# A change to a kernel

A Trainium2 kernel in raw Bass for eight cores. Each change is traced through the code before it is run; then its result is given, and at the end why.

## The inputs

From the reference program:

~~~python
kernel_name = 'mk_macaron_d1_jaxref_1024_ffc624'
def setup_inputs(seed: int = 0):
    np.random.seed(seed)
    _w = jnp.asarray
    def _L0_attn_setup():
        import jax, jax.numpy as jnp
        import numpy as np
        DIM = 1024
        H = 16
        D = DIM // H
        CS = 64
        SCALE = D ** (-0.5)
        key = jax.random.key(seed)
        k1, k2, k3 = jax.random.split(key, 3)
        B, N = (4, 4096)
        x = jax.random.normal(k1, (B, N, DIM), dtype=jnp.float32)
        W_qkv = jax.random.normal(k2, (DIM, 3 * DIM), dtype=jnp.float32) * DIM ** (-0.5)
        W_out = jax.random.normal(k3, (DIM, DIM), dtype=jnp.float32) * DIM ** (-0.5)
        return {'x': x, 'W_qkv': W_qkv, 'W_out': W_out}
    _L0_attn_in = _L0_attn_setup()
    def _L0_ffn_setup():
        import jax, jax.numpy as jnp
        import numpy as np
        OUT_FEATURES = 512
        IN_FEATURES = 512
        def _unfold_tt(G1, G2):
            W = jnp.einsum('abcd,cefg->abefdg', G1, G2)
            return W.reshape(OUT_FEATURES, IN_FEATURES)
        key = jax.random.key(seed)
        ks = jax.random.split(key, 5)
        std = np.sqrt(2.0 / IN_FEATURES).astype(np.float32)
        x = jax.random.normal(ks[0], (8, 4096, 2 * IN_FEATURES), dtype=jnp.float32)
        G1_R = jax.random.uniform(ks[1], (1, 32, 4, 32), jnp.float32, -std, std)
        G2_R = jax.random.uniform(ks[2], (4, 16, 1, 16), jnp.float32, -std, std)
        G1_I = jax.random.uniform(ks[3], (1, 32, 4, 32), jnp.float32, -std, std)
        G2_I = jax.random.uniform(ks[4], (4, 16, 1, 16), jnp.float32, -std, std)
        bias_real = jnp.zeros((OUT_FEATURES,), jnp.float32)
        bias_imag = jnp.zeros((OUT_FEATURES,), jnp.float32)
        return {'x': x, 'G1_R': G1_R, 'G2_R': G2_R, 'G1_I': G1_I, 'G2_I': G2_I, 'bias_real': bias_real, 'bias_imag': bias_imag}
    _L0_ffn_in = _L0_ffn_setup()
    _d = {
        "L0_attn_x": _L0_attn_in["x"],
        "L0_attn_W_qkv": _L0_attn_in["W_qkv"],
        "L0_attn_W_out": _L0_attn_in["W_out"],
        "L0_ffn_G1_R": _L0_ffn_in["G1_R"],
        "L0_ffn_G2_R": _L0_ffn_in["G2_R"],
        "L0_ffn_G1_I": _L0_ffn_in["G1_I"],
        "L0_ffn_G2_I": _L0_ffn_in["G2_I"],
        "L0_ffn_bias_real": _L0_ffn_in["bias_real"],
        "L0_ffn_bias_imag": _L0_ffn_in["bias_imag"],
    }
    _x0 = _d["L0_attn_x"]
    _d["L0_attn_x"] = jax.random.normal(jax.random.fold_in(jax.random.key(seed), 1), (8, 2048, 1024), dtype=_x0.dtype)
    del _x0
    return _d
~~~

## The kernel

This version passes the check below. Parts that the changes do not touch are left out, as marked.

~~~python
import numpy as np
import concourse.bass as bass
import concourse.mybir as mybir
from concourse.bass_utils import run_bass_kernel_spmd
from concourse.alu_op_type import AluOpType
from contextlib import ExitStack
F32 = mybir.dt.float32
BF16 = mybir.dt.bfloat16
AF = mybir.ActivationFunctionType
AX = mybir.AxisListType
ADD, SUB, MULT, MAX = AluOpType.add, AluOpType.subtract, AluOpType.mult, AluOpType.max
EQ = AluOpType.is_equal
T = 2048
DM = 1024
NT = 16
NB = 4
EPS = 1e-5
SCALE = 0.125
XSLOTS = 14
RING = 6
NS = 4
GS = SCALE / 64.0
GC = 40.0
FFN_A = [("f1", 4), ("f1", 11), ("f1", 14), ("f2", 8)]
FFN_B = [("f1", 5), ("f2", 0), ("f1", 15), ("f2", 9)]
FFN_C = [("f1", 6), ("f2", 1), ("f2", 4), ("f2", 10)]
FFN_E = [("f1", 7), ("f2", 2), ("f2", 5), ("f2", 11)]
FFN_D = [[("f1", 8), ("f1", 9), ("f1", 10)],
# ... lines 29 to 31 left out
FFN_ORDER = [("f1", t) for t in range(NS)]
for _b in range(NB):
    FFN_ORDER += [FFN_A[_b], FFN_B[_b], FFN_C[_b], FFN_E[_b]] + FFN_D[_b]
RING_AT = {d: k for k, d in enumerate(FFN_ORDER)}
PIECES = []
# ... lines 37 to 50 left out
PIECE_AT = {d: n for n, d in enumerate(PIECES)}
BANK, BEFORE, EMPTIED, ADDED = {}, {}, {}, {}
# ... lines 53 to 79 left out
SIDE = [
# ... lines 81 to 85 left out
EARLY = [[], [("n2", 8), ("n2", 9)], [("n2", 12), ("n2", 13)], []]
MID = [[("n2", 4)], [("n2", 10)], [("n2", 14)], []]
LATE = [[("n2", 5), ("n2", 6), ("n2", 7), ("n1", 8), ("n1", 9), ("n1", 10)],
        [("n2", 11), ("n1", 12), ("n1", 13)],
        [("n2", 15), ("n3", 6), ("n3", 7)],
        [("n3", t) for t in range(12, 16)]]
NORMS = [("n1", 0), ("n1", 1), ("n1", 2), ("n2", 0), ("n1", 3), ("n2", 1), ("n2", 2), ("n2", 3)]
for _b in range(NB):
    for _f in sorted(SIDE[_b]):
        NORMS += SIDE[_b][_f]
    NORMS += EARLY[_b] + MID[_b] + LATE[_b]
STAGED = {d: k for k, d in enumerate(NORMS)}
SIDE_ST = [{0: 4, 1: 5, 2: 6, 3: 7}, {0: 11}, {0: 14, 1: 15}, {}]
OUT_ST = [{0: 8, 1: 9, 2: 10}, {4: 12, 5: 13}, {}, {}]
PRO = [("T", 0), ("F", 0), ("T", 1), ("F", 1), ("T", 2), ("L", 0), ("F", 2), ("T", 3), ("L", 1),
       ("F", 3), ("L", 2), ("L", 3)]
TURNS = [d for d in PRO if d[0] != "F"]
TURN_AT = {d: k for k, d in enumerate(TURNS)}
def by_act(which, t):
    return (which == "n1" and t < NS) or (which == "n3" and t >= 12)
BY_POOL = [d for d in NORMS if not by_act(*d)]
SCALED = {d: k + 1 for k, d in enumerate(BY_POOL)}
def by_pe(which, t):
    return (which == "n1" and t < NS) or (which == "n2" and t < 4)
def tr_count(which, t):
    kinds = [w for w in ("n1", "n2", "n3") if not by_pe(w, t)]
    return 16 * (kinds.index(which) + 1)
C_MASK, C_GM, C_BD, C_IND, C_PRE, C_END = 0, 64, 72, 76, 140, 652
G_A, G_M, G_END = 128, 256, 264
class Steps:
    def __init__(self, sem):
        self.sem = sem
        self.n = 0
    def up(self, instr):
        instr.then_inc(self.sem, 1)
        self.n += 1
def build_program():
    nc = bass.Bass("TRN2", target_bir_lowering=False)
    x_in = nc.dram_tensor("x_in", [T, DM], F32, kind="ExternalInput").ap()
    w_qk = nc.dram_tensor("w_qk", [4, 128, 2, 8, 256], F32, kind="ExternalInput").ap()
    w_v = nc.dram_tensor("w_v", [2, 128, 8, 512], F32, kind="ExternalInput").ap()
    w_out = nc.dram_tensor("w_out", [128, 8, DM], F32, kind="ExternalInput").ap()
    gab_in = nc.dram_tensor("gab_in", [128, G_END], F32, kind="ExternalInput").ap()
    bias_in = nc.dram_tensor("bias_in", [128, DM], F32, kind="ExternalInput").ap()
    cst_in = nc.dram_tensor("cst_in", [128, C_END], F32, kind="ExternalInput").ap()
    y_out = nc.dram_tensor("y_out", [T, DM], F32, kind="ExternalOutput").ap()
    with ExitStack() as st:
        def sb(name, shape, dt):
            return st.enter_context(nc.sbuf_tensor(name, shape, dt))
        def sem(name):
            return st.enter_context(nc.semaphore(name))
# ... lines 137 to 140 left out
        wqk = sb("wqk", [128, 2, 8, DM], BF16)
# ... lines 142 to 144 left out
        ln2t = sb("ln2t", [128, 8, 512], BF16)
        qT = sb("qT", [128, 8, 512], BF16)
        kT = sb("kT", [128, 2, 512], BF16)
        v_sb = sb("v_sb", [128, 4, DM], BF16)
        PT = sb("PT", [128, 8, 4, 128], BF16)
        stage = sb("stage", [128, 3, DM], BF16)
        junk = sb("junk", [128, DM], BF16)
        P = sb("P", [128, 3, 512], BF16)
# ... lines 153 to 155 left out
        msig = sb("msig", [128, 512], BF16)
        bd = sb("bd", [128, 256], BF16)
# ... lines 158 to 171 left out
        rstd = sb("rstd", [128, 48], F32)
# ... lines 173 to 185 left out
        D = st.enter_context(nc.psum_tensor("D", [128, 2048], F32))
        SS = st.enter_context(nc.psum_tensor("SS", [128, 1024], F32))
        PVt = st.enter_context(nc.psum_tensor("PVt", [128, 1024], F32))
        w_ps = [D[:, 0:1024], D[:, 1024:2048], SS[:], PVt[:]]
        def turn_ps(what, t):
            ps = (SS, PVt)[t % 2 if what == "T" else 1 - t % 2]
            return ps[:, 0:512].bitcast(BF16).rearrange("p (f t) -> p f t", t=128)
        def sums_ps(t):
            return (SS, PVt)[t % 2][:, 512:1024].rearrange("p (f t) -> p f t", t=128)
        def expand(eng, e0):
            a = gab[:, G_A + e0 * 16:G_A + e0 * 16 + 64].rearrange("p (e j) -> p e j", j=16)
            m = gab[:, G_M:G_END]
            return eng.tensor_tensor(
                ga[:, e0 * 128:e0 * 128 + 512].rearrange("p (e d j) -> p e d j", d=8, j=16),
                a.unsqueeze(2).broadcast_to((128, 4, 8, 16)),
                m.unsqueeze(1).unsqueeze(3).broadcast_to((128, 4, 8, 16)), MULT)
        def bank(d):
            return D[:, BANK[d] * 512:BANK[d] * 512 + 512]
        s_piece, s_smm, s_csum, s_pre = sem("s_piece"), sem("s_smm"), sem("s_csum"), sem("s_pre")
        s_gate, s_pv, s_wmm, s_tp, s_tm = (sem("s_gate"), sem("s_pv"), sem("s_wmm"), sem("s_tp"),
                                            sem("s_tm"))
        s_ev, s_exp, s_gexp, s_aev = sem("s_ev"), sem("s_exp"), sem("s_gexp"), sem("s_aev")
        s_wr, s_te, s_ts, s_rs = sem("s_wr"), sem("s_te"), sem("s_ts"), sem("s_rs")
        s_seed = sem("s_seed")
        s_n = {"n1": sem("s_n1"), "n2": sem("s_n2"), "n3": sem("s_n3")}
        s_wd, s_le, s_sub, s_rc = sem("s_wd"), sem("s_le"), sem("s_sub"), sem("s_rc")
        s_gx = sem("s_gx")
        s_add = sem("s_add")
        s_st = {"n1": sem("s_st1"), "n2": sem("s_st2"), "n3": sem("s_st3")}
# ... lines 215 to 221 left out
        s_pt = [sem(f"s_pt{f}") for f in range(8)]
        s_xl = [sem(f"s_xl{t}") for t in range(NT)]
        s_y = [sem(f"s_y{t}") for t in range(NT)]
        s_wl = [sem(f"s_wl{i}") for i in range(6)]
        s_wo, s_cst, s_bias, s_g = sem("s_wo"), sem("s_cst"), sem("s_bias"), sem("s_g")
        a_step, d_step, g_step = Steps(sem("a_step")), Steps(sem("d_step")), Steps(sem("g_step"))
        XP_AT = {}
        for w0, t0 in NORMS:
            if w0 != "n2" and not by_pe(w0, t0):
                XP_AT["f1" if w0 == "n1" else "f2", t0] = len(XP_AT) + 1
        def xs(t):
            return x_sb[:, t % XSLOTS, :]
        def w_from(r):
            return w_ps[r].rearrange("p (e m) -> p m e", e=8)
        def w_to(w, eh):
            return w[:].rearrange("p k (b e) -> p (k b) e", e=16)[:, :, eh * 8:eh * 8 + 8]
        def wi_at(eh):
            return wi32[:, eh * 1024:eh * 1024 + 1024].rearrange("p (m e) -> p m e", e=8)
        block = st.enter_context(nc.Block())
        @block.tensor
        def _(te):
            def empty_bank(d):
                if BEFORE[d] is not None:
                    how, n = EMPTIED[BEFORE[d]]
                    if how == "e":
                        te.wait_ge(s_ev, n)
                    else:
                        te.wait_ge(s_add, n)
            def ffn_piece(kind, t, what):
                d = (kind, t, what)
                empty_bank(d)
                lhs = lnf[:, RING_AT[kind, t] % RING]
                w, at = {"r": (ws, 4), "i": (wd, 0), "s": (wr, 8)}[what]
                for i in range(4):
                    mm = te.matmul(bank(d), lhs[:, at + i, :], w[:, i, :], start=i == 0, stop=i == 3)
                mm.then_inc(s_piece, 1)
            def ffn_tile(kind, t):
                wait_turned(kind, t)
                ffn_piece(kind, t, "r")
                ffn_piece(kind, t, "i")
                te.wait_ge(s_xp, XP_AT[kind, t])
                ffn_piece(kind, t, "s")
            def wait_turned(kind, t):
                which = "n1" if kind == "f1" else "n3"
                te.wait_ge(s_tr[t], tr_count(which, t))
            def out_tile(t):
                for h in range(2):
                    empty_bank(("w", t, h))
                for i in range(8):
                    for h in range(2):
                        mm = te.matmul(bank(("w", t, h)), attT[:, i, t % 4 * 128:t % 4 * 128 + 128],
                                       wo[:, i, h * 512:h * 512 + 512], start=i == 0, stop=i == 7)
                        if i == 7:
                            mm.then_inc(s_piece, 1)
            def q_piece(b, f):
                d = ("q", b, f)
                empty_bank(d)
                if b == 0 and f % 2 == 0:
                    te.wait_ge(s_wl[f // 2], 16)
                for i in range(8):
                    mm = te.matmul(bank(d), wqk[:, 0, i, f * 128:f * 128 + 128], ln2t[:, i, :],
                                   start=i == 0, stop=i == 7)
                mm.then_inc(s_piece, 1)
            def k_piece(b, f):
                d = ("k", b, f)
                empty_bank(d)
                for i in range(8):
                    mm = te.matmul(bank(d), wqk[:, 1, i, f * 128:f * 128 + 128], ln2t[:, i, :],
                                   start=i == 0, stop=i == 7)
                mm.then_inc(s_piece, 1)
            def v_piece(b, f):
                d = ("v", b, f)
                empty_bank(d)
                if b == 0 and f % 4 == 0:
                    te.wait_ge(s_wl[4 + f // 4], 16)
                half, i4 = f // 4, f % 4
                for i in range(8):
                    mm = te.matmul(bank(d), ln2t[:, i, i4 * 128:i4 * 128 + 128],
                                   wv[:, i, half * 512:half * 512 + 512], start=i == 0, stop=i == 7)
                mm.then_inc(s_piece, 1)
            def scores(b, f):
                u = 8 * b + f
                te.wait_ge(s_ev, EMPTIED["k", b, f][1])
                so = f % 2 * 512
                if u < 2:
                    te.matmul(SS[:, so:so + 512].rearrange("p (c k) -> p c k", k=64), idn[:],
                              maskneg.unsqueeze(1).broadcast_to((128, 8, 64)),
                              start=True, stop=False, skip_group_check=True)
                else:
                    te.wait_ge(s_seed, u - 1)
                for c in range(8):
                    for hp in range(2):
                        rows = slice(hp * 64, hp * 64 + 64)
                        mm = te.matmul(SS[rows, so + c * 64:so + c * 64 + 64],
                                       qT[rows, f, c * 64:c * 64 + 64],
                                       kT[rows, f % 2, c * 64:c * 64 + 64],
                                       start=False, stop=True, skip_group_check=True)
                mm.then_inc(s_smm, 1)
            def gates(b):
                te.wait_ge(s_glh, 4 * b + 4)
                if b > 0:
                    te.wait_ge(s_aev, 4 * b - 1)
                for f in range(8):
                    g = f // 2
                    mm = te.matmul(PVt[32 * g:32 * g + 32, 512:1024], glh[:, f, :],
                                   qT[:, f, :], start=f % 2 == 0, stop=f % 2 == 1,
                                   skip_group_check=True)
                mm.then_inc(s_gate, 1)
            def chunk_sums(b):
                te.wait_ge(s_ev, EMPTIED["v", b, 7][1])
                for i4 in range(4):
                    t = 4 * b + i4
                    for g in range(4):
                        mm = te.matmul(PVt[32 * g:32 * g + 32, 0:256], ind[:, 30 - 2 * t:62 - 2 * t],
                                       v_sb[:, i4, g * 256:g * 256 + 256],
                                       start=i4 == 0, stop=i4 == 3, skip_group_check=True)
                mm.then_inc(s_csum, 1)
            def prefix_sums(b):
                te.wait_ge(s_chv, b + 1)
                te.matmul(PVt[:, 256:512], pre[:, b * 128:b * 128 + 128], chv[:],
                          start=True, stop=True, skip_group_check=True).then_inc(s_pre, 1)
            def pv(b, j):
                ps = (PVt, SS)[j % 2]
                if j == 0:
                    te.wait_ge(s_ms, b + 1)
                    te.wait_ge(s_bd, b + 1)
                elif j == 1:
                    te.wait_ge(s_exp, 8 * b + 8)
                else:
                    te.wait_ge(s_aev, 4 * b + j - 1)
                te.wait_ge(s_pt[2 * j], 16 * (b + 1))
                te.wait_ge(s_pt[2 * j + 1], 16 * (b + 1))
                tok = msig[32 * j:32 * j + 32, :].rearrange("p (c par q) -> p par c q", par=2, q=64)
                for fp in range(2):
                    for par in range(2):
                        te.matmul(ps[:, par * 512 + fp * 256:par * 512 + fp * 256 + 256],
                                  bd[32 * j:32 * j + 32, fp * 128:fp * 128 + 128],
                                  tok[:, par], start=fp == 0, stop=False, skip_group_check=True)
                for fp in range(2):
                    f = 2 * j + fp
                    for c in range(8):
                        par, i4 = c % 2, c // 2
                        col = par * 512 + fp * 256 + i4 * 64
                        for hp in range(2):
                            d = f * 128 + hp * 64
                            mm = te.matmul(
                                ps[hp * 64:hp * 64 + 64, col:col + 64],
                                v_sb[par * 64:par * 64 + 64, i4, d:d + 64],
                                PT[par * 64:par * 64 + 64, f, i4, hp * 64:hp * 64 + 64],
                                start=False, stop=True, skip_group_check=True)
                mm.then_inc(s_pv, 1)
            te.wait_ge(s_g, 16)
            te.wait_ge(s_gx, 1)
            for e in range(8):
                if e == 4:
                    te.wait_ge(s_gy, 1)
                for r in (2, 3, 0, 1):
                    rows = slice(32 * r, 32 * r + 32)
                    mm = te.matmul(w_ps[r][:, e * 128:e * 128 + 128], ga[rows, e * 128:e * 128 + 128],
                                   gb[rows, :], start=True, stop=True, skip_group_check=True)
            mm.then_inc(s_wmm, 1)
            for what, t in PRO:
                if what == "F":
                    te.wait_ge(s_te, t + 1)
                    if t == 0:
                        te.wait_ge(s_wd, 4)
                        te.wait_ge(s_wr, 4)
                    ffn_piece("f1", t, "r")
                    ffn_piece("f1", t, "i")
                    te.wait_ge(s_ts, t + 1)
                    ffn_piece("f1", t, "s")
                    continue
                te.wait_ge(s_n["n1" if what == "T" else "n2"], t + 1)
                if what == "T" and t < 2:
                    te.wait_ge(s_wr, t + 1)
                    te.wait_ge(s_set, 2)
                elif what == "T":
                    te.wait_ge(s_ts, t - 1)
                    if t == 3:
                        te.wait_ge(s_le, 1)
                else:
                    te.wait_ge(s_ts, t + 2 if t < 3 else 3)
                    if t >= 2:
                        te.wait_ge(s_le, t - 1)
                src = stage[:, STAGED["n1" if what == "T" else "n2", t] % 3, :]
                for i in range(8):
                    mm = te.transpose(turn_ps(what, t)[:, i, :], src[:, i * 128:i * 128 + 128], idn[:])
                mm.then_inc(s_tp, 1)
                if what == "T":
                    for i in range(4):
                        for h in range(2):
                            o = h * 512 + i * 128
                            mm = te.matmul(sums_ps(t)[:, i, :], src[:, o:o + 128], idn[:],
                                           start=h == 0, stop=h == 1, skip_group_check=True)
                    mm.then_inc(s_tm, 1)
            for b in range(NB):
                if b == 0:
                    te.wait_ge(s_le, 4)
                    te.wait_ge(s_cst, 16)
                else:
                    for t in range(4 * b, 4 * b + 4):
                        te.wait_ge(s_tr[t], tr_count("n2", t))
                q_piece(b, 0)
                k_piece(b, 0)
                for f in range(1, 8):
                    q_piece(b, f)
                    scores(b, f - 1)
                    k_piece(b, f)
                    if f >= 2:
                        v_piece(b, f - 2)
                scores(b, 7)
# ... lines 433 to 442 left out
                prefix_sums(b)
                ffn_tile(*FFN_B[b])
                pv(b, 0)
                pv(b, 1)
                ffn_tile(*FFN_C[b])
                pv(b, 2)
                pv(b, 3)
                ffn_tile(*FFN_E[b])
                te.wait_ge(s_aev, 4 * b + 4)
                if b == 0:
                    te.wait_ge(s_wo, 32)
# ... lines 454 to 458 left out
        def _(sc):
            sc.preload_act_table_set("natural_log_exp_and_others")
            def column(which, t):
                m = 16 * (int(which[1]) - 1) + t
                return slice(m, m + 1)
            def squares(which, t):
                m = column(which, t)
                sc.wait_ge(s_st[which], t + 1)
                sc.wait_ge(a_step.sem, a_step.n)
                a_step.up(sc.activation(junk[:], xs(t), AF.Square, bias=negm[:, m],
                                        accum_out=ssq[:, m]))
# ... lines 470 to 481 left out
            def normalise(which, t):
                if not by_act(which, t):
                    scale_of(which, t).then_inc(s_rs, 1)
                    return
                m = column(which, t)
                k = STAGED[which, t]
                a_step.up(scale_of(which, t))
                sc.wait_ge(a_step.sem, a_step.n)
                a_step.up(sc.activation(nmr[:, m], negm[:, m], AF.Identity, scale=rstd[:, m]))
                sc.wait_ge(a_step.sem, a_step.n)
                if k >= 3:
                    w0, t0 = NORMS[k - 3]
                    if by_pe(w0, t0):
                        sc.wait_ge(s_tm if w0 == "n1" else s_tp,
                                   t0 + 1 if w0 == "n1" else TURN_AT["L", t0] + 1)
                    else:
                        sc.wait_ge(s_tr[t0], tr_count(w0, t0))
                sc.activation(stage[:, k % 3, :], xs(t), AF.Identity, bias=nmr[:, m],
                              scale=rstd[:, m]).then_inc(s_n[which], 1)
            def turned(t):
                sc.wait_ge(s_tp, TURN_AT["T", t] + 1)
                sc.copy(lnf[:, t % RING, 0:8], turn_ps("T", t)).then_inc(s_te, 1)
                sc.wait_ge(s_tm, t + 1)
                sc.copy(lnf[:, t % RING, 8:12], sums_ps(t)).then_inc(s_ts, 1)
            sc.wait_ge(s_set, 1)
            sc.wait_ge(s_dset, 1)
            sc.wait_ge(s_wmm, 1)
            for eh in range(2):
                sc.mul(wi_at(eh), w_from(2 + eh), 0.5).then_inc(s_wr, 1)
            sc.mul(w_to(wr, 1), w_from(1), 0.5).then_inc(s_wr, 1)
            normalise("n1", 0)
            sc.wait_ge(s_wd, 2)
            sc.mul(w_to(wr, 0), w_from(0), 0.5).then_inc(s_wr, 1)
            turned(0)
            normalise("n1", 1)
            turned(1)
            normalise("n1", 2)
            normalise("n2", 0)
            turned(2)
            normalise("n1", 3)
            normalise("n2", 1)
            turned(3)
            normalise("n2", 2)
            normalise("n2", 3)
            for b in range(NB):
                def exp_unit(f):
                    u = 8 * b + f
                    sc.wait_ge(s_sub, u + 1)
                    if u >= 3:
                        sc.wait_ge(s_pt[(f - 3) % 8], 16 * (b + (f >= 3)))
                    sc.activation(P[:, u % 3, :], SS[:, f % 2 * 512:f % 2 * 512 + 512], AF.Exp,
                                  scale=SCALE).then_inc(s_exp, 1)
                def seed(f):
                    sc.copy(SS[:, f % 2 * 512:f % 2 * 512 + 512].rearrange("p (c k) -> p c k", k=64),
                            maskneg.unsqueeze(1).broadcast_to((128, 8, 64))).then_inc(s_seed, 1)
                def evict_v(f):
                    d = ("v", b, f)
                    sc.wait_ge(s_piece, PIECE_AT[d] + 1)
                    if b > 0:
                        sc.wait_ge(s_pv, 4 * b)
                    half, i4 = f // 4, f % 4
                    sc.copy(v_sb[:, i4, half * 512:half * 512 + 512], bank(d)).then_inc(s_ev, 1)
                for f in range(8):
                    u = 8 * b + f
                    d = ("q", b, f)
                    sc.wait_ge(s_piece, PIECE_AT[d] + 1)
                    sc.copy(qT[:, f, :], bank(d)).then_inc(s_ev, 1)
                    d = ("k", b, f)
                    sc.wait_ge(s_piece, PIECE_AT[d] + 1)
                    if u >= 2:
                        sc.wait_ge(s_smm, u - 1)
                        sc.wait_ge(s_kred, u - 1)
                    sc.copy(kT[:, f % 2, :], bank(d)).then_inc(s_ev, 1)
                    if f >= 1:
                        exp_unit(f - 1)
# ... lines 557 to 575 left out
                def evict_pv(j):
                    sc.wait_ge(s_pv, 4 * b + j + 1)
                    src = (PVt, SS)[j % 2][:].rearrange("p (par c q) -> p c par q", par=2, q=64)
                    dst = attT[:, 2 * j:2 * j + 2, :].rearrange(
                        "p f (c par q) -> p (f c) par q", par=2, q=64)
                    sc.copy(dst, src).then_inc(s_aev, 1)
# ... lines 582 to 596 left out
        def _(v):
            def stats(which, t):
                m = 16 * (int(which[1]) - 1) + t
                o = bn[:, t % 2, :]
                d_step.up(v.bn_stats(o[:, 0:6], xs(t)[:, 0:512]))
                d_step.up(v.bn_stats(o[:, 6:12], xs(t)[:, 512:1024]))
                v.wait_ge(d_step.sem, d_step.n)
                d_step.up(v.bn_aggr(mv[:, m, :], o))
                v.wait_ge(d_step.sem, d_step.n)
                v.tensor_scalar(negm[:, m:m + 1], mv[:, m, 0:1], -1.0, None,
                                MULT).then_inc(s_st[which], 1)
            def stats_in(t):
                v.wait_ge(s_xl[t], 16)
                stats("n1", t)
            def mean_of(which, t):
                m = 16 * (int(which[1]) - 1) + t
                v.wait_ge(s_add, ADDED["f1" if which == "n2" else "w", t])
                v.tensor_scalar(negm[:, m:m + 1], msum[:, m:m + 1], -1.0 / DM, None,
                                MULT).then_inc(s_st[which], 1)
            def add_parts(kind, t):
                if kind == "f1":
                    v.wait_ge(s_b1, t + 1)
                else:
                    v.wait_ge(s_b3, t + 1)
                r, i = (kind, t, "r"), (kind, t, "i")
                if BANK[r] == 3:
                    v.wait_ge(s_piece, PIECE_AT[r] + 1)
                    v.tensor_tensor(xs(t)[:, 0:512], bank(r), xs(t)[:, 0:512], ADD).then_inc(s_add, 1)
                    v.wait_ge(s_piece, PIECE_AT[i] + 1)
                    v.tensor_tensor(xs(t)[:, 512:1024], bank(i), xs(t)[:, 512:1024],
                                    ADD).then_inc(s_add, 1)
                else:
                    v.wait_ge(s_piece, PIECE_AT[i] + 1)
                    ps = D[:, BANK[r] * 512:BANK[r] * 512 + 1024]
                    v.tensor_tensor(xs(t), ps, xs(t), ADD).then_inc(s_add, 1)
            def add_both(kind, t):
                d = (kind, t, "s")
                v.wait_ge(s_piece, PIECE_AT[d] + 1)
                v.wait_ge(s_add, ADDED[kind, t] - 1)
                x2 = xs(t).rearrange("p (h c) -> p h c", h=2)
                both = bank(d).unsqueeze(1).broadcast_to((128, 2, 512))
                if kind == "f1":
                    v.scalar_tensor_tensor(x2, both, 1.0, x2, MULT, ADD,
                                           accum_out=msum[:, 16 + t:17 + t]).then_inc(s_add, 1)
                    mean_of("n2", t)
                else:
                    v.tensor_tensor(x2, both, x2, ADD).then_inc(s_add, 1)
            def add_out(t):
                v.wait_ge(s_piece, PIECE_AT["w", t, 1] + 1)
                v.wait_ge(s_n["n2"], t + 1)
                b0 = BANK["w", t, 0] * 512
                v.scalar_tensor_tensor(xs(t), D[:, b0:b0 + 1024], 1.0, xs(t), MULT, ADD,
                                       accum_out=msum[:, 32 + t:33 + t]).then_inc(s_add, 1)
                mean_of("n3", t)
            def turned(t):
                v.wait_ge(s_tp, TURN_AT["L", t] + 1)
                v.tensor_copy(ln2t[:, :, t * 128:t * 128 + 128],
                              turn_ps("L", t)).then_inc(s_le, 1)
            d_step.up(v.memset(gcl[:, 0:1], GC / GS))
            v.memset(gcl[:, 1:2], GC).then_inc(s_dset, 1)
# ... lines 657 to 667 left out
            for eh in range(2):
                v.wait_ge(s_wr, (1, 3)[eh])
                v.scalar_tensor_tensor(w_to(ws, eh), w_from(eh), -0.5, wi_at(eh),
                                       MULT, SUB).then_inc(s_wd, 1)
                v.scalar_tensor_tensor(w_to(wd, eh), w_from(eh), -0.5, wi_at(eh),
                                       MULT, ADD).then_inc(s_wd, 1)
            stats_in(2)
            add_parts("f1", 0)
            add_both("f1", 0)
            stats_in(3)
            add_parts("f1", 1)
            add_both("f1", 1)
            turned(0)
            add_parts("f1", 2)
            add_both("f1", 2)
            turned(1)
            add_parts("f1", 3)
            add_both("f1", 3)
            turned(2)
            turned(3)
            for b in range(NB):
                def soft_end(f):
# ... lines 690 to 772 left out
        def _(g):
            def load_qk(i):
                o = i * 256
                g.dma_start(out=wqk[:, :, :, o:o + 256], in_=w_qk[i]).then_inc(s_wl[i], 16)
            def load_v(i):
                o = i * 512
                g.dma_start(out=wv[:, :, o:o + 512], in_=w_v[i]).then_inc(s_wl[4 + i], 16)
            def shift_scale(which, t):
                m = 16 * (int(which[1]) - 1) + t
                k = STAGED[which, t]
                g.wait_ge(s_rs, SCALED[which, t])
                if k >= 3:
                    w0, t0 = NORMS[k - 3]
                    if by_pe(w0, t0):
                        g.wait_ge(s_tm if w0 == "n1" else s_tp,
                                  t0 + 1 if w0 == "n1" else TURN_AT["L", t0] + 1)
                    else:
                        g.wait_ge(s_tr[t0], tr_count(w0, t0))
                g.tensor_scalar(stage[:, k % 3, :], xs(t), negm[:, m:m + 1], rstd[:, m:m + 1],
                                ADD, MULT).then_inc(s_n[which], 1)
            def add_bias(which, t):
                g.wait_ge(s_n[which], t + 1)
                g.tensor_tensor(xs(t), xs(t), bias_sb[:], ADD).then_inc(
                    s_b1 if which == "n1" else s_b3, 1)
            def halves(which, t):
                kind = "f1" if which == "n1" else "f2"
                lhs = lnf[:, RING_AT[kind, t] % RING]
                g.wait_ge(s_tr[t], tr_count(which, t))
                g.tensor_tensor(lhs[:, 8:12], lhs[:, 0:4], lhs[:, 4:8], ADD).then_inc(s_xp, 1)
            def scale_p(b, f):
                u = 8 * b + f
                p3 = P[:, u % 3, :].rearrange("p (c k) -> p c k", k=64)
                g.wait_ge(s_rc, u + 1)
                g.tensor_tensor(p3, p3, smr[:, u % 2].unsqueeze(2).broadcast_to((128, 8, 64)),
                                MULT).then_inc(s_pn, 1)
# ... lines 808 to 811 left out
                            channel_multiplier=-1).then_inc(s_set, 1)
            g.wait_ge(s_g, 16)
            expand(g, 4).then_inc(s_gy, 1)
            g.wait_ge(s_xl[1], 16)
            load_qk(0)
            g.wait_ge(s_bias, 16)
            g.tensor_scalar(bias_sb[:], bias_sb[:], 0.5, 1.0, MULT, MULT).then_inc(s_half, 1)
            g.wait_ge(s_half, 1)
            load_v(0)
            g.dma_start(out=cst[:], in_=cst_in).then_inc(s_cst, 16)
            add_bias("n1", 0)
            load_qk(1)
            add_bias("n1", 1)
            load_qk(2)
            shift_scale("n2", 0)
            add_bias("n1", 2)
            load_v(1)
            shift_scale("n2", 1)
            add_bias("n1", 3)
            load_qk(3)
            shift_scale("n2", 2)
            shift_scale("n2", 3)
            for i in range(2):
                o = i * 512
                g.dma_start(out=wo[:, :, o:o + 512], in_=w_out[:, :, o:o + 512]).then_inc(s_wo, 16)
            for b in range(NB):
                turning = []
                for f in range(8):
                    if f >= 1:
                        scale_p(b, f - 1)
                    for d in turning:
                        halves(*d)
                    turning = SIDE[b].get(f, [])
                    for d in turning:
                        shift_scale(*d)
                        add_bias(*d)
                scale_p(b, 7)
                for d in turning:
                    halves(*d)
                turning = []
                for d in EARLY[b] + MID[b] + LATE[b]:
                    if not by_act(*d):
                        shift_scale(*d)
                    if d[0] != "n2":
                        add_bias(*d)
                    for d0 in turning:
# ... lines 858 to 862 left out
        def _(sync):
            def store(t):
                sync.wait_ge(s_add, ADDED["f2", t])
                sync.dma_start(out=y_out[t * 128:t * 128 + 128, :], in_=xs(t)).then_inc(s_y[t], 16)
            def turn(which, t):
                src = stage[:, STAGED[which, t] % 3, :]
                sync.wait_ge(s_n[which], t + 1)
                if which == "n2":
                    sync.wait_ge(s_piece, PIECE_AT["v", t // 4 - 1, 7] + 1)
                    o = t % 4 * 128
                    sync.dma_start_transpose(ln2t[:, :, o:o + 128], src).then_inc(s_tr[t], 16)
                else:
                    k = RING_AT["f1" if which == "n1" else "f2", t]
                    if k >= RING:
                        kind, t0 = FFN_ORDER[k - RING]
                        sync.wait_ge(s_piece, PIECE_AT[kind, t0, "s"] + 1)
                    sync.dma_start_transpose(lnf[:, k % RING, 0:8], src).then_inc(s_tr[t], 16)
            def turn_p(b, f):
                u = 8 * b + f
                sync.wait_ge(s_pn, u + 1)
                if b > 0:
                    sync.wait_ge(s_pv, 4 * b - 3 + f // 2)
                sync.dma_start_transpose(PT[:, f], P[:, u % 3, :]).then_inc(s_pt[f], 16)
            def load(t):
                sync.dma_start(out=xs(t), in_=x_in[t * 128:t * 128 + 128, :]).then_inc(s_xl[t], 16)
            sync.dma_start(out=gab, in_=gab_in).then_inc(s_g, 16)
            load(0)
            load(1)
            sync.dma_start(out=bias_sb[:], in_=bias_in).then_inc(s_bias, 16)
            for t in range(2, 8):
                load(t)
            for b in range(NB):
# ... lines 895 to 899 left out
                for f in range(8):
                    if f >= 2:
                        turn_p(b, f - 2)
                    if b == 0 and f in (2, 4, 6):
                        load(f + 6)
                        load(f + 7)
                    if f >= 1:
                        for which, t in SIDE[b].get(f - 1, []):
                            turn(which, t)
# ... lines 909 to 912 left out
                if b == 1:
# ... lines 914 to 920 left out
                    for t in (14, 15):
                        sync.wait_ge(s_y[t - XSLOTS], 16)
                        load(t)
                    turn("n1", 12)
# ... lines 925 to 961 left out
def kernel(L0_attn_x, L0_attn_W_qkv, L0_attn_W_out, L0_ffn_G1_R, L0_ffn_G2_R,
           L0_ffn_G1_I, L0_ffn_G2_I, L0_ffn_bias_real, L0_ffn_bias_imag):
    B = L0_attn_x.shape[0]
# ... lines 965 to 996 left out
~~~

## The check

Each version is built for the chip and then run in the instruction-level simulator with its race detector on. The run must end, and the outputs must be finite and agree with the reference within bounds. A version can fail by a data race, a semaphore race, a deadlock, NaN or inf, wrong values, a read of memory that it has not written, or a refusal by the build. The simulator fills memory that was never written with NaN and refuses most reads of bytes that still belong to an earlier tile.

## Change 1, to the kernel above

~~~diff
--- before.py
+++ after.py
@@ -89,7 +89,7 @@
         [("n2", 11), ("n1", 12), ("n1", 13)],
         [("n2", 15), ("n3", 6), ("n3", 7)],
         [("n3", t) for t in range(12, 16)]]
-NORMS = [("n1", 0), ("n1", 1), ("n1", 2), ("n2", 0), ("n1", 3), ("n2", 1), ("n2", 2), ("n2", 3)]
+NORMS = [("n1", t) for t in range(NS)] + [("n2", t) for t in range(NS)]
 for _b in range(NB):
     for _f in sorted(SIDE[_b]):
         NORMS += SIDE[_b][_f]
@@ -97,14 +97,16 @@
 STAGED = {d: k for k, d in enumerate(NORMS)}
 SIDE_ST = [{0: 4, 1: 5, 2: 6, 3: 7}, {0: 11}, {0: 14, 1: 15}, {}]
 OUT_ST = [{0: 8, 1: 9, 2: 10}, {4: 12, 5: 13}, {}, {}]
-PRO = [("T", 0), ("F", 0), ("T", 1), ("F", 1), ("T", 2), ("L", 0), ("F", 2), ("T", 3), ("L", 1),
-       ("F", 3), ("L", 2), ("L", 3)]
-TURNS = [d for d in PRO if d[0] != "F"]
+PRO = [("T", 0), ("T", 1), ("F", 0), ("T", 2), ("F", 1), ("T", 3), ("F", 2), ("L", 0), ("F", 3),
+       ("L", 1), ("Q", 0), ("L", 2), ("L", 3)]
+TURNS = [d for d in PRO if d[0] in "TL"]
 TURN_AT = {d: k for k, d in enumerate(TURNS)}
 def by_act(which, t):
-    return (which == "n1" and t < NS) or (which == "n3" and t >= 12)
+    return (which in ("n1", "n2") and t == 3) or (which == "n3" and t >= 12)
 BY_POOL = [d for d in NORMS if not by_act(*d)]
 SCALED = {d: k + 1 for k, d in enumerate(BY_POOL)}
+DONE = {d: sum(e[0] == d[0] and by_act(*e) == by_act(*d) for e in NORMS[:k + 1])
+        for k, d in enumerate(NORMS)}
 def by_pe(which, t):
     return (which == "n1" and t < NS) or (which == "n2" and t < 4)
 def tr_count(which, t):
@@ -188,8 +190,8 @@
         PVt = st.enter_context(nc.psum_tensor("PVt", [128, 1024], F32))
         w_ps = [D[:, 0:1024], D[:, 1024:2048], SS[:], PVt[:]]
         def turn_ps(what, t):
-            ps = (SS, PVt)[t % 2 if what == "T" else 1 - t % 2]
-            return ps[:, 0:512].bitcast(BF16).rearrange("p (f t) -> p f t", t=128)
+            o = 0 if what == "T" or t < 2 else 512
+            return (SS, PVt)[t % 2][:, o:o + 512].bitcast(BF16).rearrange("p (f t) -> p f t", t=128)
         def sums_ps(t):
             return (SS, PVt)[t % 2][:, 512:1024].rearrange("p (f t) -> p f t", t=128)
         def expand(eng, e0):
@@ -208,6 +210,7 @@
         s_wr, s_te, s_ts, s_rs = sem("s_wr"), sem("s_te"), sem("s_ts"), sem("s_rs")
         s_seed = sem("s_seed")
         s_n = {"n1": sem("s_n1"), "n2": sem("s_n2"), "n3": sem("s_n3")}
+        s_na = {"n1": sem("s_na1"), "n2": sem("s_na2"), "n3": sem("s_na3")}
         s_wd, s_le, s_sub, s_rc = sem("s_wd"), sem("s_le"), sem("s_sub"), sem("s_rc")
         s_gx = sem("s_gx")
         s_add = sem("s_add")
@@ -229,6 +232,8 @@
         for w0, t0 in NORMS:
             if w0 != "n2" and not by_pe(w0, t0):
                 XP_AT["f1" if w0 == "n1" else "f2", t0] = len(XP_AT) + 1
+        def wait_norm(eng, which, t):
+            eng.wait_ge((s_na if by_act(which, t) else s_n)[which], DONE[which, t])
         def xs(t):
             return x_sb[:, t % XSLOTS, :]
         def w_from(r):
@@ -321,7 +326,7 @@
                 te.wait_ge(s_glh, 4 * b + 4)
                 if b > 0:
                     te.wait_ge(s_aev, 4 * b - 1)
-                for f in range(8):
+                for f in (0, 2, 4, 6, 1, 3, 5, 7):
                     g = f // 2
                     mm = te.matmul(PVt[32 * g:32 * g + 32, 512:1024], glh[:, f, :],
                                    qT[:, f, :], start=f % 2 == 0, stop=f % 2 == 1,
@@ -341,35 +346,37 @@
                 te.matmul(PVt[:, 256:512], pre[:, b * 128:b * 128 + 128], chv[:],
                           start=True, stop=True, skip_group_check=True).then_inc(s_pre, 1)
             def pv(b, j):
-                ps = (PVt, SS)[j % 2]
                 if j == 0:
                     te.wait_ge(s_ms, b + 1)
                     te.wait_ge(s_bd, b + 1)
-                elif j == 1:
                     te.wait_ge(s_exp, 8 * b + 8)
                 else:
-                    te.wait_ge(s_aev, 4 * b + j - 1)
-                te.wait_ge(s_pt[2 * j], 16 * (b + 1))
-                te.wait_ge(s_pt[2 * j + 1], 16 * (b + 1))
-                tok = msig[32 * j:32 * j + 32, :].rearrange("p (c par q) -> p par c q", par=2, q=64)
+                    te.wait_ge(s_aev, 4 * b + 2)
                 for fp in range(2):
                     for par in range(2):
-                        te.matmul(ps[:, par * 512 + fp * 256:par * 512 + fp * 256 + 256],
-                                  bd[32 * j:32 * j + 32, fp * 128:fp * 128 + 128],
-                                  tok[:, par], start=fp == 0, stop=False, skip_group_check=True)
-                for fp in range(2):
-                    f = 2 * j + fp
-                    for c in range(8):
-                        par, i4 = c % 2, c // 2
-                        col = par * 512 + fp * 256 + i4 * 64
-                        for hp in range(2):
-                            d = f * 128 + hp * 64
-                            mm = te.matmul(
-                                ps[hp * 64:hp * 64 + 64, col:col + 64],
-                                v_sb[par * 64:par * 64 + 64, i4, d:d + 64],
-                                PT[par * 64:par * 64 + 64, f, i4, hp * 64:hp * 64 + 64],
-                                start=False, stop=True, skip_group_check=True)
-                mm.then_inc(s_pv, 1)
+                        for jj in (j, j + 1):
+                            r = slice(32 * jj, 32 * jj + 32)
+                            tok = msig[r].rearrange("p (c par q) -> p par c q", par=2, q=64)
+                            o = par * 512 + fp * 256
+                            te.matmul((PVt, SS)[jj % 2][:, o:o + 256],
+                                      bd[r, fp * 128:fp * 128 + 128], tok[:, par],
+                                      start=fp == 0, stop=False, skip_group_check=True)
+                for jj in (j, j + 1):
+                    te.wait_ge(s_pt[2 * jj], 16 * (b + 1))
+                    te.wait_ge(s_pt[2 * jj + 1], 16 * (b + 1))
+                    for fp in range(2):
+                        f = 2 * jj + fp
+                        for c in range(8):
+                            par, i4 = c % 2, c // 2
+                            col = par * 512 + fp * 256 + i4 * 64
+                            for hp in range(2):
+                                d = f * 128 + hp * 64
+                                mm = te.matmul(
+                                    (PVt, SS)[jj % 2][hp * 64:hp * 64 + 64, col:col + 64],
+                                    v_sb[par * 64:par * 64 + 64, i4, d:d + 64],
+                                    PT[par * 64:par * 64 + 64, f, i4, hp * 64:hp * 64 + 64],
+                                    start=False, stop=True, skip_group_check=True)
+                    mm.then_inc(s_pv, 1)
             te.wait_ge(s_g, 16)
             te.wait_ge(s_gx, 1)
             for e in range(8):
@@ -380,7 +387,24 @@
                     mm = te.matmul(w_ps[r][:, e * 128:e * 128 + 128], ga[rows, e * 128:e * 128 + 128],
                                    gb[rows, :], start=True, stop=True, skip_group_check=True)
             mm.then_inc(s_wmm, 1)
+            def qk_half(which, f, h):
+                d = (which, 0, f)
+                if h == 0:
+                    empty_bank(d)
+                    te.wait_ge(s_wl[0], 16)
+                c = slice(h * 256, h * 256 + 256)
+                for i in range(8):
+                    mm = te.matmul(bank(d)[:, c], wqk[:, "qk".index(which), i, f * 128:f * 128 + 128],
+                                   ln2t[:, i, c], start=i == 0, stop=i == 7, skip_group_check=True)
+                if h == 1:
+                    mm.then_inc(s_piece, 1)
             for what, t in PRO:
+                if what == "Q":
+                    te.wait_ge(s_le, 2)
+                    for f in range(2):
+                        qk_half("q", f, 0)
+                        qk_half("k", f, 0)
+                    continue
                 if what == "F":
                     te.wait_ge(s_te, t + 1)
                     if t == 0:
@@ -391,18 +415,14 @@
                     te.wait_ge(s_ts, t + 1)
                     ffn_piece("f1", t, "s")
                     continue
-                te.wait_ge(s_n["n1" if what == "T" else "n2"], t + 1)
+                wait_norm(te, "n1" if what == "T" else "n2", t)
                 if what == "T" and t < 2:
                     te.wait_ge(s_wr, t + 1)
                     te.wait_ge(s_set, 2)
                 elif what == "T":
                     te.wait_ge(s_ts, t - 1)
-                    if t == 3:
-                        te.wait_ge(s_le, 1)
                 else:
-                    te.wait_ge(s_ts, t + 2 if t < 3 else 3)
-                    if t >= 2:
-                        te.wait_ge(s_le, t - 1)
+                    te.wait_ge(s_ts, 3 + t % 2)
                 src = stage[:, STAGED["n1" if what == "T" else "n2", t] % 3, :]
                 for i in range(8):
                     mm = te.transpose(turn_ps(what, t)[:, i, :], src[:, i * 128:i * 128 + 128], idn[:])
@@ -421,12 +441,20 @@
                 else:
                     for t in range(4 * b, 4 * b + 4):
                         te.wait_ge(s_tr[t], tr_count("n2", t))
-                q_piece(b, 0)
-                k_piece(b, 0)
+                if b == 0:
+                    qk_half("q", 0, 1)
+                    qk_half("k", 0, 1)
+                    qk_half("q", 1, 1)
+                    scores(0, 0)
+                    qk_half("k", 1, 1)
+                else:
+                    q_piece(b, 0)
+                    k_piece(b, 0)
                 for f in range(1, 8):
-                    q_piece(b, f)
-                    scores(b, f - 1)
-                    k_piece(b, f)
+                    if b > 0 or f > 1:
+                        q_piece(b, f)
+                        scores(b, f - 1)
+                        k_piece(b, f)
                     if f >= 2:
                         v_piece(b, f - 2)
                 scores(b, 7)
@@ -443,10 +471,8 @@
                 prefix_sums(b)
                 ffn_tile(*FFN_B[b])
                 pv(b, 0)
-                pv(b, 1)
                 ffn_tile(*FFN_C[b])
                 pv(b, 2)
-                pv(b, 3)
                 ffn_tile(*FFN_E[b])
                 te.wait_ge(s_aev, 4 * b + 4)
                 if b == 0:
@@ -497,7 +523,7 @@
                     else:
                         sc.wait_ge(s_tr[t0], tr_count(w0, t0))
                 sc.activation(stage[:, k % 3, :], xs(t), AF.Identity, bias=nmr[:, m],
-                              scale=rstd[:, m]).then_inc(s_n[which], 1)
+                              scale=rstd[:, m]).then_inc(s_na[which], 1)
             def turned(t):
                 sc.wait_ge(s_tp, TURN_AT["T", t] + 1)
                 sc.copy(lnf[:, t % RING, 0:8], turn_ps("T", t)).then_inc(s_te, 1)
@@ -506,21 +532,21 @@
             sc.wait_ge(s_set, 1)
             sc.wait_ge(s_dset, 1)
             sc.wait_ge(s_wmm, 1)
-            for eh in range(2):
-                sc.mul(wi_at(eh), w_from(2 + eh), 0.5).then_inc(s_wr, 1)
+            sc.mul(wi_at(0), w_from(2), 0.5).then_inc(s_wr, 1)
+            normalise("n1", 0)
+            sc.mul(wi_at(1), w_from(3), 0.5).then_inc(s_wr, 1)
             sc.mul(w_to(wr, 1), w_from(1), 0.5).then_inc(s_wr, 1)
-            normalise("n1", 0)
+            normalise("n1", 1)
             sc.wait_ge(s_wd, 2)
             sc.mul(w_to(wr, 0), w_from(0), 0.5).then_inc(s_wr, 1)
             turned(0)
-            normalise("n1", 1)
             turned(1)
             normalise("n1", 2)
+            normalise("n1", 3)
+            turned(2)
             normalise("n2", 0)
-            turned(2)
-            normalise("n1", 3)
+            turned(3)
             normalise("n2", 1)
-            turned(3)
             normalise("n2", 2)
             normalise("n2", 3)
             for b in range(NB):
@@ -643,7 +669,7 @@
                     v.tensor_tensor(x2, both, x2, ADD).then_inc(s_add, 1)
             def add_out(t):
                 v.wait_ge(s_piece, PIECE_AT["w", t, 1] + 1)
-                v.wait_ge(s_n["n2"], t + 1)
+                wait_norm(v, "n2", t)
                 b0 = BANK["w", t, 0] * 512
                 v.scalar_tensor_tensor(xs(t), D[:, b0:b0 + 1024], 1.0, xs(t), MULT, ADD,
                                        accum_out=msum[:, 32 + t:33 + t]).then_inc(s_add, 1)
@@ -672,17 +698,17 @@
                 v.scalar_tensor_tensor(w_to(wd, eh), w_from(eh), -0.5, wi_at(eh),
                                        MULT, ADD).then_inc(s_wd, 1)
             stats_in(2)
+            stats_in(3)
             add_parts("f1", 0)
             add_both("f1", 0)
-            stats_in(3)
             add_parts("f1", 1)
             add_both("f1", 1)
-            turned(0)
             add_parts("f1", 2)
             add_both("f1", 2)
-            turned(1)
+            turned(0)
             add_parts("f1", 3)
             add_both("f1", 3)
+            turned(1)
             turned(2)
             turned(3)
             for b in range(NB):
@@ -791,7 +817,7 @@
                 g.tensor_scalar(stage[:, k % 3, :], xs(t), negm[:, m:m + 1], rstd[:, m:m + 1],
                                 ADD, MULT).then_inc(s_n[which], 1)
             def add_bias(which, t):
-                g.wait_ge(s_n[which], t + 1)
+                wait_norm(g, which, t)
                 g.tensor_tensor(xs(t), xs(t), bias_sb[:], ADD).then_inc(
                     s_b1 if which == "n1" else s_b3, 1)
             def halves(which, t):
@@ -812,46 +838,50 @@
                             channel_multiplier=-1).then_inc(s_set, 1)
             g.wait_ge(s_g, 16)
             expand(g, 4).then_inc(s_gy, 1)
-            g.wait_ge(s_xl[1], 16)
-            load_qk(0)
+            shift_scale("n1", 0)
             g.wait_ge(s_bias, 16)
             g.tensor_scalar(bias_sb[:], bias_sb[:], 0.5, 1.0, MULT, MULT).then_inc(s_half, 1)
+            shift_scale("n1", 1)
+            load_qk(0)
             g.wait_ge(s_half, 1)
+            add_bias("n1", 0)
             load_v(0)
+            shift_scale("n1", 2)
+            add_bias("n1", 1)
+            add_bias("n1", 2)
+            load_qk(1)
+            shift_scale("n2", 0)
+            add_bias("n1", 3)
+            shift_scale("n2", 1)
+            load_qk(2)
+            shift_scale("n2", 2)
             g.dma_start(out=cst[:], in_=cst_in).then_inc(s_cst, 16)
-            add_bias("n1", 0)
-            load_qk(1)
-            add_bias("n1", 1)
-            load_qk(2)
-            shift_scale("n2", 0)
-            add_bias("n1", 2)
             load_v(1)
-            shift_scale("n2", 1)
-            add_bias("n1", 3)
             load_qk(3)
-            shift_scale("n2", 2)
-            shift_scale("n2", 3)
             for i in range(2):
                 o = i * 512
                 g.dma_start(out=wo[:, :, o:o + 512], in_=w_out[:, :, o:o + 512]).then_inc(s_wo, 16)
+            for t in range(8, XSLOTS):
+                g.dma_start(out=xs(t), in_=x_in[t * 128:t * 128 + 128, :]).then_inc(s_xl[t], 16)
             for b in range(NB):
-                turning = []
                 for f in range(8):
                     if f >= 1:
                         scale_p(b, f - 1)
-                    for d in turning:
+                    for d in SIDE[b].get(f - 2, []):
                         halves(*d)
-                    turning = SIDE[b].get(f, [])
-                    for d in turning:
+                    for d in SIDE[b].get(f, []):
                         shift_scale(*d)
                         add_bias(*d)
                 scale_p(b, 7)
-                for d in turning:
-                    halves(*d)
                 turning = []
                 for d in EARLY[b] + MID[b] + LATE[b]:
-                    if not by_act(*d):
-                        shift_scale(*d)
+                    if b == 3:
+                        for d0 in turning:
+                            halves(*d0)
+                        add_bias(*d)
+                        turning = [d]
+                        continue
+                    shift_scale(*d)
                     if d[0] != "n2":
                         add_bias(*d)
                     for d0 in turning:
@@ -866,7 +896,7 @@
                 sync.dma_start(out=y_out[t * 128:t * 128 + 128, :], in_=xs(t)).then_inc(s_y[t], 16)
             def turn(which, t):
                 src = stage[:, STAGED[which, t] % 3, :]
-                sync.wait_ge(s_n[which], t + 1)
+                wait_norm(sync, which, t)
                 if which == "n2":
                     sync.wait_ge(s_piece, PIECE_AT["v", t // 4 - 1, 7] + 1)
                     o = t % 4 * 128
@@ -900,9 +930,6 @@
                 for f in range(8):
                     if f >= 2:
                         turn_p(b, f - 2)
-                    if b == 0 and f in (2, 4, 6):
-                        load(f + 6)
-                        load(f + 7)
                     if f >= 1:
                         for which, t in SIDE[b].get(f - 1, []):
                             turn(which, t)
~~~

### Trace

1. The hunks, in order.
 - NORMS: prologue now n1 0..3, then n2 0..3 (stage slots).
 - PRO, TURNS, `by_act`, new DONE: PE order, s_tp counts, owner of each normalise.
 - `turn_ps`: L0/L1 in low halves, L2/L3 in high halves of SS/PVt.
 - New s_na and `wait_norm`.
 - `gates`: f order 0,2,4,6,1,3,5,7.
 - `pv`: works on pairs; PVt and SS interleaved.
 - `qk_half`, "Q" entry: D banks, ln2t, s_wl[0].
 - PRO waits, head of block 0.
 - `normalise` increments s_na; ScalarE prologue reordered.
 - `add_out`, `add_bias`, `turn` use `wait_norm`; VectorE prologue reordered.
 - GpSimd prologue reordered, x loads 8..13 moved there, halves one trip later, b == 3 branch.

2. Counts of s_rs and s_n. BY_POOL begins n1 0,1,2, n2 0,1,2, so SCALED is 1..6. ScalarE runs normalise n1 0,1,2,3, n2 0,1,2,3; n1 3 and n2 3 go to `.then_inc(s_na[which], 1)`. GpSimd runs shift_scale n1 0,1,2, n2 0,1,2. DONE for (n2,4) is 4 on s_n; for (n1,3) it is 1 on s_na. Each semaphore now has one incrementing engine, so no wait can be met by another engine's increment.

3. Stage slots: k 0..7 use slots 0,1,2,0,1,2,0,1. k=3 waits s_tm 1, k=4 s_tm 2, k=5 s_tm 3, k=6 s_tm 4 (n1 3), k=7 waits s_tp TURN_AT[L0]+1 = 5. TURNS is T0..T3, L0..L3. k=8 then waits s_tp 6. Every reuse follows its PE reader; matmuls complete in program order.

4. PSUM in PRO. T0 waits s_wr 1 (SS read), T1 s_wr 2 (PVt read). T2 waits s_ts 1, T3 s_ts 2, which follow both ScalarE copies. L0 and L2 need s_ts 3 (T2's SS), L1 and L3 need s_ts 4 (T3's PVt): `te.wait_ge(s_ts, 3 + t % 2)`. Does L2 collide with VectorE reading L0? L0 is SS[:,0:512], L2 SS[:,512:1024], two different banks. Block 0 scores come after `te.wait_ge(s_le, 4)`, so all L reads have ended.

5. Is there a cycle in the prologue? ScalarE: wi0 (s_wr 1), n1 0, wi1, wr1 (s_wr 3), n1 1, then s_wd 2. VectorE eh 0 needs s_wr 1, eh 1 s_wr 3; neither needs s_wr 4. stats of tiles 0 and 1 are in lines left out, before that loop. GpSimd's `expand(g, 4)` precedes its first wait on s_rs, so s_wmm can arrive. F0 needs s_te 1, s_wd 4, s_wr 4.
 VectorE does adds 0,1,2, turned(0), add 3, turned(1). turned(0) needs s_tp 5, issued before F3. L0 needs n2 0 scaled, from ScalarE after turned(2) and mean_of n2 0. add 3 needs s_b1 4: GpSimd's add_bias n1 3 after shift n2 0, with s_na n1 1 from ScalarE before turned(2), and stats_in(3) now precedes all adds. No wait points backwards.

6. Q at PE: `te.wait_ge(s_le, 2)` means turned(1), which follows add_both f1 3 on VectorE. Four pieces q0,k0,q1,k1 open at once; would one wait for another's eviction? The bank table is left out; twelve f1 pieces over four banks, with `BANK[r] == 3` handled separately, fit a plain rotation, giving banks 0,1,2,3, whose former users F2s, F3r, F3i, F3s are all added by then. s_piece order stays q0,k0,q1,k1 as `h == 1` increments.

7. Does the second half's start=True harm columns 0:256? The Trainium skill's PSUM page states that first_mm clears the bank's bits and not its data, and the first half's eight matmuls have finished. The second half overwrites 256:512, then adds. Half 0 reads ln2t columns 0:256, of tiles 0 and 1; turned(2) writes 256:384, disjoint. ScalarE evicts only after the h=1 increment. Weights for f 0 and 1 are columns 0:256, `s_wl[0]`. In the loop f=1 is skipped in block 0, and scores(0,0) sits before k1's second half as before. q_piece(0,2) waits s_wl[1].

8. gates: starts at f=0,2,4,6 touch quadrants 0..3 of one bank, then 1,3,5,7 accumulate. By that same page a start clears only the quadrants written, so the four open groups are independent. f=7 is last and carries s_gate.

9. pv(b,0): now waits s_exp 8b+8 ahead of both. Row tile 32·jj writes only PVt for even jj and SS for odd jj, so two row tiles of tok matmuls never share a bank. fp=0 starts the bank, fp=1 finds clear bits and overwrites, then products add. s_pv rises once per jj, four a block. pv(b,2) waits s_aev 4b+2: both banks evicted. While PE adds to SS for jj=1, ScalarE reads PVt.

10. add_bias n1 0..2 overwrites xs after GpSimd's own shift_scale via s_n; n1 3 via s_na. scale_of is left out. add_out(3) waits s_na n2 1, after ScalarE's read of xs(3).

11. x loads 8..13: slots 8..13 have no earlier tile at XSLOTS = 14, and each has its own s_xl. They are plain F32 copies, issued after s_rs 6, hence after the weight build. The removed s_xl[1] wait only guarded load_qk(0), whose target wqk has no reader before s_wl. cst is loaded later, after shift n2 2; PE's printed s_cst wait is after PRO, and nothing GpSimd waits for before that needs it.

12. halves: `SIDE[b].get(f - 2, [])` for f up to 7 serves keys 0..5. Would a key 6 or 7 lose its halves? SIDE is left out; at most about five entries fit per block, and SIDE_ST keys are 0..3, so keys up to 5 are plausible though not proven. At trip f the sync turn of key f-2 is issued at trip f-1, after turn_p(f-3), fed by scale_p(f-3) at GpSimd trip f-2; no cycle.

13. b == 3: EARLY and MID are empty, LATE is n3 12..15, all by_act. halves(12) now precedes add_bias(13). It needs turn n3 12, whose ring predecessor is an f2 tile six places earlier, already biased. `turning = [d]` leaves tile 15 for the closing lines, left out in part. For b < 3 no listed entry is by_act, so dropping the test alters nothing.

14. Weighing: no printed line yields a race, cycle or wrong count. The riskiest new access is the four half-filled D banks read at eviction; the `h == 1` increment and the s_le 2 wait close it. What remains open is SIDE's keys and the bank table. The forecast is a pass.

Verdict before the run: it passes the check (chance of passing: 82 in 100).

### Result

The version passed the check. It also gave the right result on a Trainium2 chip.

## Why change 1 passed

A near version failed with a semaphore race:

~~~text
SemaphoreRace: Pool (I-5062) waits for semaphore $118 s_n1 >= 3, which can be met by Pool (I-5059) (incremented it to 3) and also by Activation (I-3304) (incremented it to 4): on hardware the wait may pass after either.
~~~

From that version to this one:

~~~diff
--- before.py
+++ after.py
@@ -106,4 +106,6 @@
 BY_POOL = [d for d in NORMS if not by_act(*d)]
 SCALED = {d: k + 1 for k, d in enumerate(BY_POOL)}
+DONE = {d: sum(e[0] == d[0] and by_act(*e) == by_act(*d) for e in NORMS[:k + 1])
+        for k, d in enumerate(NORMS)}
 def by_pe(which, t):
     return (which == "n1" and t < NS) or (which == "n2" and t < 4)
@@ -209,4 +211,5 @@
         s_seed = sem("s_seed")
         s_n = {"n1": sem("s_n1"), "n2": sem("s_n2"), "n3": sem("s_n3")}
+        s_na = {"n1": sem("s_na1"), "n2": sem("s_na2"), "n3": sem("s_na3")}
         s_wd, s_le, s_sub, s_rc = sem("s_wd"), sem("s_le"), sem("s_sub"), sem("s_rc")
         s_gx = sem("s_gx")
@@ -230,4 +233,6 @@
             if w0 != "n2" and not by_pe(w0, t0):
                 XP_AT["f1" if w0 == "n1" else "f2", t0] = len(XP_AT) + 1
+        def wait_norm(eng, which, t):
+            eng.wait_ge((s_na if by_act(which, t) else s_n)[which], DONE[which, t])
         def xs(t):
             return x_sb[:, t % XSLOTS, :]
@@ -411,5 +416,5 @@
                     ffn_piece("f1", t, "s")
                     continue
-                te.wait_ge(s_n["n1" if what == "T" else "n2"], t + 1)
+                wait_norm(te, "n1" if what == "T" else "n2", t)
                 if what == "T" and t < 2:
                     te.wait_ge(s_wr, t + 1)
@@ -519,5 +524,5 @@
                         sc.wait_ge(s_tr[t0], tr_count(w0, t0))
                 sc.activation(stage[:, k % 3, :], xs(t), AF.Identity, bias=nmr[:, m],
-                              scale=rstd[:, m]).then_inc(s_n[which], 1)
+                              scale=rstd[:, m]).then_inc(s_na[which], 1)
             def turned(t):
                 sc.wait_ge(s_tp, TURN_AT["T", t] + 1)
@@ -665,5 +670,5 @@
             def add_out(t):
                 v.wait_ge(s_piece, PIECE_AT["w", t, 1] + 1)
-                v.wait_ge(s_n["n2"], t + 1)
+                wait_norm(v, "n2", t)
                 b0 = BANK["w", t, 0] * 512
                 v.scalar_tensor_tensor(xs(t), D[:, b0:b0 + 1024], 1.0, xs(t), MULT, ADD,
@@ -813,5 +818,5 @@
                                 ADD, MULT).then_inc(s_n[which], 1)
             def add_bias(which, t):
-                g.wait_ge(s_n[which], t + 1)
+                wait_norm(g, which, t)
                 g.tensor_tensor(xs(t), xs(t), bias_sb[:], ADD).then_inc(
                     s_b1 if which == "n1" else s_b3, 1)
@@ -892,5 +897,5 @@
             def turn(which, t):
                 src = stage[:, STAGED[which, t] % 3, :]
-                sync.wait_ge(s_n[which], t + 1)
+                wait_norm(sync, which, t)
                 if which == "n2":
                     sync.wait_ge(s_piece, PIECE_AT["v", t // 4 - 1, 7] + 1)
~~~

The easiest place to break was the split of one norm stage between two engines. Under the new `by_act`, GpSimd normalises n1 tiles 0, 1, 2 and ScalarE tile 3, and likewise for n2. A count such as `t + 1` then says how many norms finished, not which.

The near version did this: `shift_scale` and `normalise` both incremented `s_n[which]`. The message shows Pool waiting for `s_n1 >= 3`, which Pool's third increment or Activation's increment can meet. The waiting instruction is likely `add_bias("n1", 2)`, which writes `xs(2)`. If Activation's tile 3 came first, the count could reach 3 before GpSimd's tile 2 was done, with its read of `xs(2)` possibly unfinished.

This version sends ScalarE's increments to `s_na[which]`. `DONE` counts only norms of the same kind and engine, up to and including the norm itself, and `wait_norm` picks the matching semaphore: (n1, 2) waits `s_n` 3, and (n1, 3) waits `s_na` 1. The rule, that a wait must not be reachable by an increment of another engine that is ordered neither after the wait nor after the increments the wait counted, fits the message. The older kernel also mixed engines on `s_n1`, but ScalarE did tiles 0 to 3 and GpSimd only later ones, so the two did not compete for one count.

The trace in hindsight. Step 2 decided it: one incrementing engine for `s_n` and another for `s_na`, with counts 4 and 1 recounted correctly. Step 9 has one wrong number: "both banks evicted"; PVt and SS are 1024 fp32 columns each, two banks apiece, so four, and the wait `4 * b + 2` still covers all of them. Its "never share a bank" holds only within a pair: `jj` 0 and 2 both write PVt, and `jj` 1 and 3 both write SS, so across pairs it is the `s_aev` wait that keeps the row tiles apart. Steps 5 (tiles 0 and 1 statistics), 6 (bank rotation), 12 (keys of SIDE) and 13 (ring predecessor) rested on left-out lines or a guess. The pass leaves no fault from them in the simulator, and the chip gave the right result; it does not show the left-out tables themselves.

To carry over. When work counted by one semaphore is divided between two engines, check for each wait whether the other engine's increment can supply the count, and whether the target was recounted per engine.
